# A change to a kernel

A Trainium2 kernel in Tile for eight cores. Each change is traced through the code before it is run; then its result is given, and at the end why.

## The inputs

From the reference program:

~~~python
kernel_name = 'mk_conv_attn_hybrid_d2_conv_nhwc256_r2_eed214'
~~~

The reference program's inputs, by name, type and shape, before any split over the cores:

~~~text
x: bfloat16 [4, 48, 48, 128]
L0_conv_sin: bfloat16 [48, 48, 16]
L0_conv_cos: bfloat16 [48, 48, 16]
L0_conv_mask: bfloat16 [8, 2304, 2304]
L0_conv_Wq: bfloat16 [128, 128]
L0_conv_bq: bfloat16 [128]
L0_conv_Wk: bfloat16 [128, 128]
L0_conv_bk: bfloat16 [128]
L0_conv_Wv: bfloat16 [128, 128]
L0_conv_bv: bfloat16 [128]
L0_conv_dw_w: bfloat16 [5, 5, 1, 128]
L0_conv_dw_b: bfloat16 [128]
L0_conv_Wo: bfloat16 [128, 128]
L0_conv_bo: bfloat16 [128]
L1_attn_Wq: bfloat16 [128, 128]
L1_attn_bq: bfloat16 [128]
L1_attn_Wk: bfloat16 [128, 128]
L1_attn_bk: bfloat16 [128]
L1_attn_Wv: bfloat16 [128, 128]
L1_attn_bv: bfloat16 [128]
L1_ffn_Wr: bfloat16 [128, 8]
L1_ffn_br: bfloat16 [8]
L1_ffn_W1: bfloat16 [8, 128, 256]
L1_ffn_b1: bfloat16 [8, 256]
L1_ffn_W2: bfloat16 [8, 256, 128]
L1_ffn_b2: bfloat16 [8, 128]
L1_ffn_gamma: bfloat16 [128]
L1_ffn_beta: bfloat16 [128]
~~~

## The kernel

This version passes the check below. Parts that the changes do not touch are left out, as marked.

~~~python
import concourse.bass as bass
import concourse.tile as tile
from concourse import mybir
from concourse.masks import make_identity
DT = mybir.dt
BF = DT.bfloat16
F32 = DT.float32
AF = mybir.ActivationFunctionType
ALU = mybir.AluOpType
AX = mybir.AxisListType
GROUPS = [list(range(8))]
NT = 2304
HS = 31
RT = 62
NTL = 38
NPAD = RT * NTL
NKP = 4
NQ = 5
PIECES = [(0, 2016), (2016, 2304)]
def input_shard_spec():
    ax = ("core_a", "core_b", "hbm")
    return {
        "L0_conv_mask": (ax, None, None),
        "L0_conv_Wq": (None, ax),
        "L0_conv_Wk": (None, ax),
        "L0_conv_bq": (ax,),
        "L0_conv_bk": (ax,),
        "L0_conv_Wv": (None, ax),
        "L0_conv_bv": (ax,),
        "L0_conv_dw_w": (None, None, None, ax),
        "L0_conv_dw_b": (ax,),
    }
def kernel(tc, ins, outs):
    nc = tc.nc
    pid = nc.partition_id()
    half = pid % 2
    bo = pid // 2
    x = ins["x"]
    xf = x[:, :, :, :].rearrange("b h w c -> (b h w) c")
    outf = outs[0][:, :, :, :].rearrange("b h w c -> (b h w) c")
    const = tc.sbuf_pool(name="const", bufs=1)
    cp = const.__enter__()
    dram = tc.tile_pool(name="dram", bufs=1, space=bass.MemoryType.DRAM)
    dp = dram.__enter__()
    def cct(shape, dtype, name):
        return cp.tile(shape, dtype, name=name)
    ident = cct([128, 128], BF, "ident")
    make_identity(nc, ident[:])
    identf = cct([128, 128], F32, "identf")
    nc.gpsimd.tensor_copy(identf[:], ident[:])
    ones = cct([128, 128], BF, "ones")
    nc.gpsimd.memset(ones[:], 1.0)
    onesf = cct([128, 128], F32, "onesf")
    nc.gpsimd.memset(onesf[:], 1.0)
    eps5 = cct([128, 1], F32, "eps5")
    nc.gpsimd.memset(eps5[:], 1e-5)
    KP = [cct([128, 2, NT], BF, f"kp{j}") for j in range(NKP)]
    Q = [cct([128, 2, 2, 32], BF, f"q{j}") for j in range(NQ)]
    VA = cct([128, 18, 4, 32], BF, "va")
    C = cct([128, NT], BF, "c")
    QX1 = cct([128, 2, NPAD], BF, "qx1")
    dm = cct([128, 2, 32], BF, "dm")
    Osb = cct([128, NPAD], BF, "osb")
    LPo = cct([128, NT], BF, "LPo")
    OT = cct([128, NT], BF, "OT")
    LT = cct([8, NT], BF, "LT")
    sendP = dp.tile([8, 16, NT], BF, name="sendP")
    sendO = [dp.tile([8, 16, n1 - n0], BF, name=f"sendO{j}") for j, (n0, n1) in enumerate(PIECES)]
    sendL = [dp.tile([8, n1 - n0], BF, name=f"sendL{j}") for j, (n0, n1) in enumerate(PIECES)]
    mask = ins["L0_conv_mask"]
    def load_kp(t):
        for h in range(2):
            m0 = t * RT + HS * h
            r = min(HS, NT - m0)
            if r > 0:
                for p in range(2):
# ... lines 77 to 104 stand in the diff
        def rot4(dst, src, eng):
            for s, f in ((0, 1.0), (1, 0.25)):
                eng.tensor_scalar_mul(dst[:, 0, s, :], src[:, s, :], f)
                d2 = dst[:, 1, s, :].rearrange("p (i two) -> p i two", two=2)
                s2 = src[:, s, :].rearrange("p (i two) -> p i two", two=2)
# ... lines 110 to 118 stand in the diff
        nc.vector.tensor_copy(BR[:, 3], brow[:, 3:4, :].to_broadcast([1, 8, 16]))
        bps = ps.tile([128, 4], F32, name="bps", tag="small")
        for k in range(4):
            nc.tensor.matmul(bps[:, k:k + 1], lhsT=BR[:, k].rearrange("p a b -> p (a b)"), rhs=ones[0:1, 0:1], start=True, stop=True)
# ... lines 123 to 159 stand in the diff
        ga = pp.tile([128, 2, 4], F32, name="ga")
        nc.vector.tensor_copy(ga[:].rearrange("p a b -> p (a b)"), gps[:])
        vr = pp.tile([128, 4], F32, name="vr")
# ... lines 163 to 261 stand in the diff
                    for s in range(2):
                        nc.sync.dma_start(out=sendP[2 * b + s, :, c * 1152:(c + 1) * 1152], in_=LPs[64 * c + 16 * b:64 * c + 16 * b + 16, :])
            with tc.collective(replica_groups=GROUPS, shared_outs=[LPo[:]], sems=1) as cc:
                (recv,) = cc.sems
                n = cc.remote_dma_broadcast_einops(LPo[:], sendP[:], remote_sem=recv, rearrange="R S c n -> S (R c) n")
                cc.wait_inc(recv, n, acquire=[LPo[:]])
        out.append(send)
        return out
    def exchange(j):
        n0, n1 = PIECES[j]
        for b in range(4):
            for s in range(2):
                nc.sync.dma_start(out=sendO[j][2 * b + s], in_=Osb[32 * b:32 * b + 16, n0:n1])
                nc.sync.dma_start(out=sendL[j][2 * b + s:2 * b + s + 1, :], in_=Osb[32 * b + 16:32 * b + 17, n0:n1])
        with tc.collective(replica_groups=GROUPS, shared_outs=[OT[:, n0:n1], LT[:, n0:n1]], sems=1) as cc:
            (recv,) = cc.sems
            n = cc.remote_dma_broadcast_einops(OT[:, n0:n1], sendO[j][:], remote_sem=recv, rearrange="R S c n -> S (R c) n")
            n += cc.remote_dma_broadcast_einops(LT[:, n0:n1], sendL[j][:], remote_sem=recv, rearrange="R S n -> S R n")
# ... lines 280 to 286 stand in the diff
        def build_q(t):
            nc.gpsimd.tensor_mul(Q[t % NQ][:], QX1[:, :, t * RT:t * RT + 32].unsqueeze(2).to_broadcast([128, 2, 2, 32]),
                                 dm[:].unsqueeze(1).to_broadcast([128, 2, 2, 32]))
        def s1_item(t, c):
            w = 512 if c < 4 else 256
            ns = nset(t)
            if c == 0:
                MX[t] = mp.tile([128, 2, 5], F32, name="mx")
            a = s1p.tile([128, 2, 512], F32, name="s1")
            for h in range(ns):
                for p in range(2):
                    nc.tensor.matmul(a[64 * p:64 * p + 64, h, 0:w], lhsT=Q[t % NQ][64 * h:64 * h + 64, p].rearrange("k b n -> k (b n)"),
                                     rhs=KP[t % NKP][64 * h:64 * h + 64, p, c * 512:c * 512 + w], start=True, stop=True)
            nc.vector.reduce_max(MX[t][:, 0:ns, c], a[:, 0:ns, 0:w], axis=AX.X)
            if c == 4:
                MR[t] = mp.tile([128, 2], BF, name="m2")
# ... lines 303 to 309 stand in the diff
            for h in range(ns):
                nc.sync.dma_start(out=Q[t % NQ][64 * h + 32:64 * h + 33].rearrange("o p b n -> o (p b n)"), in_=mr[h:h + 1, :])
        def st_item(t, k):
            ns = nset(t)
            if k == 0:
                P_[t] = ptp.tile([128, 2, 18, 4, 32], BF, name="P")
            nm = 4 if k < 4 else 2
            aa = [stp.tile([128, 4, 4, 32], F32, name="st") for _ in range(ns)]
            for j in range(nm):
                i = 4 * k + j
                for p in range(2):
                    for h in range(ns):
                        for u in range(2):
                            nc.tensor.matmul(aa[h][64 * u:64 * u + 64, j, 2 * p:2 * p + 2], lhsT=KP[t % NKP][64 * h:64 * h + 64, p, i * 128 + 64 * u:i * 128 + 64 * u + 64],
                                             rhs=Q[t % NQ][64 * h:64 * h + 64, p], start=True, stop=True)
            for h in range(ns):
# ... lines 326 to 363 stand in the diff
    def ct(shape, dtype, name):
        return lp_.tile(shape, dtype, name=name)
    XR = ct([128, 18, 128], F32, "xr")
    wo = ct([128, 128], BF, "wo")
    nc.gpsimd.dma_start(out=wo[:], in_=ins["L0_conv_Wo"][:, :])
    bor = ct([1, 128], BF, "bor")
    nc.gpsimd.dma_start(out=bor[:], in_=ins["L0_conv_bo"][:].unsqueeze(0))
    with tc.sbuf_pool(name="xrp", bufs=1) as pp, tc.psum_pool(name="xrps", bufs=2) as ps:
        xo = pp.tile([128, 18, 128], BF, name="xo")
        nc.gpsimd.dma_start(out=xo[:], in_=xf[bass.ds(bo * NT, NT), :].rearrange("(i p) c -> p i c", p=128))
        for g in range(6):
            pj = ps.tile([128, 3, 128], F32, name="pj4", tag="pj")
            for i in range(3):
                k = g * 3 + i
                nc.tensor.matmul(pj[:, i, :], lhsT=LPo[:, k * 128:(k + 1) * 128], rhs=wo[:], start=True, stop=False)
                nc.tensor.matmul(pj[:, i, :], lhsT=ones[0:1, :], rhs=bor[:], start=False, stop=False)
                nc.tensor.matmul(pj[:, i, :], lhsT=ident[:], rhs=xo[:, k, :], start=False, stop=True)
            nc.scalar.copy(XR[:, g * 3:(g + 1) * 3, :], pj[:])
    E8 = ct([8, 8, 16], BF, "E8")
    nc.gpsimd.tensor_copy(E8[:], ident[0:8, 0:8].unsqueeze(2).to_broadcast([8, 8, 16]))
    T = ct([128, 18, 128], F32, "T")
    tn = ct([128, 18, 128], BF, "tn")
    tnT = ct([128, NT], BF, "tnT")
    VB = ct([128, 18, 130], BF, "VB")
    QP = ct([128, 1152], BF, "QP")
    T2o = ct([128, 9, 128], F32, "T2o")
    def small_ln(pool, src, ntile, out_fn, eps, name):
        mvv = pool.tile([128, ntile, 2], F32, name=name + "mv")
        for i in range(ntile):
            stt = pool.tile([128, 6], F32, name=name + "st", tag=name + "st", bufs=4)
            nc.vector.bn_stats(stt[:], src[:, i, :])
            nc.vector.bn_aggr(mvv[:, i, :], stt[:])
        r = pool.tile([128, ntile], F32, name=name + "r")
        nc.scalar.activation(r[:], mvv[:, :, 1], AF.Ln, bias=eps[:])
        nc.scalar.activation(r[:], r[:], AF.Exp, scale=-0.5)
        nm = pool.tile([128, ntile], F32, name=name + "nm")
        nc.vector.tensor_mul(nm[:], mvv[:, :, 0], r[:])
        nc.vector.tensor_scalar_mul(nm[:], nm[:], -1.0)
        for i in range(ntile):
            out_fn(i, nm[:, i:i + 1], r[:, i:i + 1])
    with tc.sbuf_pool(name="p2", bufs=1) as pp, tc.psum_pool(name="p2ps", bufs=2) as ps:
        wqk = pp.tile([128, 3, 128], BF, name="wqk")
        nc.gpsimd.dma_start(out=wqk[:, 0, :], in_=ins["L1_attn_Wq"][:, :])
        nc.gpsimd.dma_start(out=wqk[:, 1, :], in_=ins["L1_attn_Wk"][:, :])
        nc.gpsimd.dma_start(out=wqk[:, 2, :], in_=ins["L1_attn_Wv"][:, :])
        brw = pp.tile([1, 2, 128], BF, name="brw")
        nc.gpsimd.dma_start(out=brw[:, 0, :], in_=ins["L1_attn_bq"][:].unsqueeze(0))
        nc.gpsimd.dma_start(out=brw[:, 1, :], in_=ins["L1_attn_bv"][:].unsqueeze(0))
        wT = pp.tile([128, 2, 128], BF, name="wT")
        tp = ps.tile([128, 2, 128], BF, name="tpw", tag="tp")
        for k in range(2):
            nc.tensor.transpose(tp[:, k, :], wqk[:, k, :], ident[:])
        nc.vector.tensor_copy(wT[:], tp[:])
        gp = ps.tile([128, 128], F32, name="gp", tag="mm")
        nc.tensor.matmul(gp[:], lhsT=wT[:, 0, :], rhs=wT[:, 1, :], start=True, stop=True)
        G = pp.tile([128, 128], BF, name="G")
        nc.vector.tensor_copy(G[:], gp[:])
        bq = pp.tile([128, 1], BF, name="bq")
        bp = ps.tile([128, 1], F32, name="bp", tag="mm")
        nc.tensor.matmul(bp[:], lhsT=brw[:, 0, :], rhs=ones[0:1, 0:1], start=True, stop=True)
        nc.vector.tensor_copy(bq[:], bp[:])
        bp2 = ps.tile([128, 1], F32, name="bp2", tag="mm")
        nc.tensor.matmul(bp2[:], lhsT=wT[:, 1, :], rhs=bq[:], start=True, stop=True)
        gcol = pp.tile([128, 1], F32, name="gcol")
        nc.vector.tensor_copy(gcol[:], bp2[:])
        bvp = ps.tile([128, 128], F32, name="bvp", tag="mm")
        nc.tensor.matmul(bvp[:], lhsT=ones[0:1, :], rhs=brw[:, 1, :], start=True, stop=True)
        bvb = pp.tile([128, 128], F32, name="bvb")
        nc.vector.tensor_copy(bvb[:], bvp[:])
        RL = pp.tile([8, NT], F32, name="RL")
        RB = pp.tile([8, NT], BF, name="RB")
        AT = pp.tile([128, NT], BF, name="AT")
        for g in range(6):
            sl = slice(g * 384, (g + 1) * 384)
            nc.scalar.activation(RL[:, sl], LT[:, sl], AF.Ln)
            nc.scalar.activation(RB[:, sl], RL[:, sl], AF.Exp, scale=-1.0)
            bc = ps.tile([128, 384], F32, name="bc", tag="mm")
            nc.tensor.matmul(bc[:], lhsT=E8[:].rearrange("p a b -> p (a b)"), rhs=RB[:, sl], start=True, stop=True)
            nc.vector.tensor_tensor(AT[:, sl], OT[:, sl], bc[:], ALU.mult)
            tt = ps.tile([128, 3, 128], F32, name="tt", tag="tt")
# ... lines 444 to 447 left out
        def ln1(i, nm, r):
            if i % 2 == 0:
                nc.scalar.activation(tn[:, i, :], T[:, i, :], AF.Identity, bias=nm, scale=r)
            else:
                nc.vector.tensor_scalar(tn[:, i, :], T[:, i, :], r, nm, ALU.mult, ALU.add)
        small_ln(pp, T, 18, ln1, eps5, "l1")
        for g in range(3):
            tp = ps.tile([128, 6, 128], BF, name="tp2", tag="tp")
            for i in range(6):
                nc.tensor.transpose(tp[:, i, :], tn[:, g * 6 + i, :], ident[:])
            nc.scalar.copy(tnT[:, g * 768:(g + 1) * 768], tp[:].rearrange("p a b -> p (a b)"))
        tnO = pp.tile([128, 1152], BF, name="tnO")
        nc.vector.tensor_copy(tnO[:], tnT[:, bass.ds(half * 1152, 1152)])
        for g in range(3):
            qp_ = ps.tile([128, 384], F32, name="qp", tag="mm")
# ... lines 463 to 465 left out
        for g in range(6):
            vp = ps.tile([128, 3, 128], F32, name="vp", tag="tt")
# ... lines 468 to 470 left out
            nc.scalar.copy(VB[:, g * 3:(g + 1) * 3, 0:128], vp[:])
        nc.gpsimd.tensor_add(T2o[:], T[:, bass.ds(half * 9, 9), :], bvb[:].unsqueeze(1).to_broadcast([128, 9, 128]))
    with tc.sbuf_pool(name="p3", bufs=2) as pp, tc.psum_pool(name="p3s1", bufs=2) as s1p, \
            tc.psum_pool(name="p3st", bufs=2) as stp, tc.psum_pool(name="p3pv", bufs=1) as pvp:
        for g in range(3):
            m = pp.tile([128, 3, 3], F32, name="m")
            for j in range(3):
                q = QP[:, (g * 3 + j) * 128:(g * 3 + j + 1) * 128]
                for c in range(2):
                    a = s1p.tile([128, 1024], F32, name="a")
                    for e in range(2):
                        c0 = c * 1024 + e * 512
                        nc.tensor.matmul(a[:, e * 512:(e + 1) * 512], lhsT=q, rhs=tnT[:, c0:c0 + 512], start=True, stop=True)
                    nc.vector.reduce_max(m[:, j, c:c + 1], a[:], axis=AX.X)
# ... lines 485 to 488 left out
            nc.vector.reduce_max(m[:, :, 2], a[:, 0:3, :], axis=AX.X)
            m2 = pp.tile([128, 3], F32, name="m2")
            nc.vector.reduce_max(m2[:], m[:], axis=AX.X)
            D = pp.tile([128, 3, 128], BF, name="D")
            for j in range(3):
                nc.vector.tensor_scalar(D[:, j, :], ident[:], m2[:, j:j + 1], -1.0, ALU.mult, ALU.mult)
            P = pp.tile([128, 18, 384], BF, name="P")
            pv = pvp.tile([128, 3, 130], F32, name="pv")
            for i in range(18):
                st = stp.tile([128, 384], F32, name="st")
                nc.tensor.matmul(st[:], lhsT=tnT[:, i * 128:(i + 1) * 128], rhs=QP[:, g * 384:(g + 1) * 384], start=True, stop=False)
                nc.tensor.matmul(st[:], lhsT=ones[:], rhs=D[:].rearrange("p a b -> p (a b)"), start=False, stop=True)
                nc.scalar.activation(P[:, i, :], st[:], AF.Exp)
                for j in range(3):
                    nc.tensor.matmul(pv[:, j, 0:129], lhsT=P[:, i, j * 128:(j + 1) * 128], rhs=VB[:, i, 0:129],
                                     start=(i == 0 and j == 0), stop=i == 17, skip_group_check=True)
            rl = pp.tile([128, 3, 1], F32, name="rl")
            nc.vector.reciprocal(rl[:], pv[:, :, 128:129])
            for j in range(3):
                nc.vector.scalar_tensor_tensor(T2o[:, g * 3 + j, :], pv[:, j, 0:128], rl[:, j, :], T2o[:, g * 3 + j, :], ALU.mult, ALU.add)
# ... lines 509 to 511 left out
    with tc.sbuf_pool(name="p4", bufs=1) as pp, tc.psum_pool(name="p4ps", bufs=2) as ps:
        W1 = pp.tile([128, 8, 256], BF, name="W1")
        nc.gpsimd.dma_start(out=W1[:], in_=ins["L1_ffn_W1"][:, :, :].rearrange("e d f -> d e f"))
        W2 = pp.tile([128, 8, 2, 128], BF, name="W2")
        nc.gpsimd.dma_start(out=W2[:], in_=ins["L1_ffn_W2"][:, :, :].rearrange("e (k p) d -> p e k d", p=128))
        b1r = pp.tile([16, 128], BF, name="b1r")
        nc.gpsimd.dma_start(out=b1r[:], in_=ins["L1_ffn_b1"][:, :].rearrange("e (k p) -> (e k) p", p=128))
        b2r = pp.tile([1, 8, 128], BF, name="b2r")
        nc.gpsimd.dma_start(out=b2r[:], in_=ins["L1_ffn_b2"][:, :].unsqueeze(0))
        gbr = pp.tile([1, 2, 128], BF, name="gbr")
        nc.gpsimd.dma_start(out=gbr[:, 0, :], in_=ins["L1_ffn_gamma"][:].unsqueeze(0))
        nc.gpsimd.dma_start(out=gbr[:, 1, :], in_=ins["L1_ffn_beta"][:].unsqueeze(0))
        wrb = pp.tile([128, 8], BF, name="wrb")
        nc.gpsimd.dma_start(out=wrb[:], in_=ins["L1_ffn_Wr"][:, :])
# ... lines 526 to 528 left out
        nc.gpsimd.dma_start(out=brb[:], in_=ins["L1_ffn_br"][:].unsqueeze(0))
        br = pp.tile([1, 8], F32, name="br")
        nc.gpsimd.tensor_copy(br[:], brb[:])
        b1p = ps.tile([128, 16], BF, name="b1p", tag="tp")
        nc.tensor.transpose(b1p[:], b1r[:], ident[0:16, 0:16])
        b1 = pp.tile([128, 8, 2], F32, name="b1")
        nc.vector.tensor_copy(b1[:].rearrange("p a b -> p (a b)"), b1p[:])
        gbp = ps.tile([128, 2, 128], F32, name="gbp", tag="mm")
# ... lines 537 to 540 left out
        def ln2(i, nm, r):
            if i % 2 == 0:
                nc.scalar.activation(u[:, i, :], T2o[:, i, :], AF.Identity, bias=nm, scale=r)
            else:
                nc.vector.tensor_scalar(u[:, i, :], T2o[:, i, :], r, nm, ALU.mult, ALU.add)
        small_ln(pp, T2o, 9, ln2, eps5, "l2")
        nc.vector.tensor_copy(ub[:], u[:])
        sp = ps.tile([128, 1], F32, name="sp", tag="mm")
# ... lines 549 to 557 left out
        for g in range(3):
            tp = ps.tile([128, 3, 128], BF, name="tp3", tag="tp")
            for i in range(3):
                nc.tensor.transpose(tp[:, i, :], ub[:, g * 3 + i, :], ident[:])
            nc.vector.tensor_copy(uT[:, g * 384:(g + 1) * 384], tp[:].rearrange("p a b -> p (a b)"))
        nc.gpsimd.tensor_add(T2o[:], T2o[:], gb[:, 1:2, :].to_broadcast([128, 9, 128]))
# ... lines 564 to 566 left out
        nc.vector.tensor_scalar_mul(m5[:, 0:4], m5[:, 0:4], 1.0 / NT)
        nc.vector.tensor_copy(m5[:, 4:5], m5[:, bass.ds(bo, 1)])
        lp = ps.tile([5, 8], F32, name="lp", tag="mm")
        nc.tensor.matmul(lp[:], lhsT=m5[:], rhs=wr[:], start=True, stop=False)
        nc.tensor.matmul(lp[:], lhsT=onesf[0:1, 0:5], rhs=br[:], start=False, stop=True)
        def softmax(src, np_, w, name, scale=None):
            mxx = pp.tile([np_, 1], F32, name=name + "m")
            nc.vector.reduce_max(mxx[:], src, axis=AX.X)
# ... lines 575 to 577 left out
            nc.scalar.activation(e[:], src, AF.Exp, bias=mxx[:], accum_out=s[:])
# ... lines 579 to 584 left out
        nc.vector.tensor_scalar(sel[:, 1:2], identf[0:5, 4:5], -float(NT), float(NT), ALU.mult, ALU.add)
        rp = ps.tile([1, 2, 8], F32, name="rp", tag="mm")
# ... lines 587 to 592 left out
        nc.vector.tensor_scalar(sc[:], sc[:], 1440.0, 1.0, ALU.mult, ALU.min)
# ... lines 594 to 599 left out
        wp = ps.tile([128, 2], F32, name="wp", tag="mm")
# ... lines 601 to 616 left out
        for g in range(3):
            for f in range(4):
                hp = ps.tile([128, 384], F32, name="hp", tag="hp")
                nc.tensor.matmul(hp[:], lhsT=W1s[:, f // 2, (f % 2) * 128:(f % 2 + 1) * 128], rhs=uT[:, g * 384:(g + 1) * 384], start=True, stop=True)
                nc.scalar.activation(HT[:, f, g * 384:(g + 1) * 384], hp[:], AF.Gelu, bias=b1s[:, f // 2, f % 2:f % 2 + 1])
        R = pp.tile([128, 9, 128], F32, name="R")
        for g in range(3):
            yp = ps.tile([128, 3, 128], F32, name="yp", tag="mm")
# ... lines 625 to 631 left out
        def ln3(i, nm, r):
            nc.vector.tensor_scalar(Z[:, i, :], R[:, i, :], r, nm, ALU.mult, ALU.add)
        small_ln(pp, R, 9, ln3, eps5, "l3")
        mine = pp.tile([128, 9, 128], BF, name="mine")
        nc.vector.tensor_mul(Z[:], Z[:], gb[:, 0:1, :].to_broadcast([128, 9, 128]))
# ... lines 637 to 642 left out
        for r in range(8):
            eng = nc.sync if r % 2 == 0 else nc.scalar
            eng.dma_start(out=outf[r * 1152:(r + 1) * 1152, :].rearrange("(i p) c -> p i c", p=128),
# ... lines 646 to 649 left out
~~~

## The check

Each version is built for the chip and then run in the instruction-level simulator with its race detector on. The run must end, and the outputs must be finite and agree with the reference within bounds. A version can fail by a data race, a semaphore race, a deadlock, NaN or inf, wrong values, a read of memory that it has not written, or a refusal by the build. The simulator fills memory that was never written with NaN and refuses most reads of bytes that still belong to an earlier tile. Tile gives a tile its slot at its first write; tiles of one tag take their slots in the order in which the code first writes them, while other ready work may be reordered; a deadlock over slots is found when the kernel is built.

## Change 1, to the kernel above

~~~diff
--- before.py
+++ after.py
@@ -77,28 +77,62 @@
                     nc.sync.dma_start(out=KP[t % NKP][64 * h + 33:64 * h + 33 + r, p, :], in_=mask[0, m0:m0 + r, :])
     pro = tc.sbuf_pool(name="pro", bufs=1)
     pp = pro.__enter__()
-    with tc.sbuf_pool(name="pro2", bufs=2) as pp2, tc.psum_pool(name="props", bufs=2) as ps:
+    with tc.sbuf_pool(name="pro2", bufs=2) as pp2, tc.psum_pool(name="props", bufs=1) as ps:
         xt = [pp2.tile([128, 18, 128], BF, name=f"xt{b}", bufs=1) for b in range(4)]
-        qs = [nc.sync, nc.scalar, nc.sync, nc.scalar]
-        for b in range(4):
-            qs[b].dma_start(out=xt[b][:], in_=xf[b * NT:(b + 1) * NT, :].rearrange("(p i) c -> p i c", i=18))
         sc2 = pp2.tile([128, 2, 18, 16], BF, name="sc2", bufs=1)
-        for k, nm in enumerate(("L0_conv_cos", "L0_conv_sin")):
-            nc.gpsimd.dma_start(out=sc2[:, k], in_=ins[nm][:, :, :].rearrange("h w d -> (h w) d").rearrange("(p i) d -> p i d", i=18))
         wsm = pp.tile([128, 2, 16], BF, name="wsm")
+        brow = pp.tile([1, 4, 16], BF, name="brow")
+        wvh = pp.tile([128, 16], BF, name="wvh")
+        dww = pp.tile([25, 16], BF, name="dww")
+        def load_x(b, eng):
+            eng.dma_start(out=xt[b][:], in_=xf[b * NT:(b + 1) * NT, :].rearrange("(p i) c -> p i c", i=18))
+        load_x(0, nc.sync)
+        load_x(1, nc.scalar)
         nc.scalar.dma_start(out=wsm[:, 0, :], in_=ins["L0_conv_Wq"][:, :])
         nc.scalar.dma_start(out=wsm[:, 1, :], in_=ins["L0_conv_Wk"][:, :])
-        brow = pp.tile([1, 4, 16], BF, name="brow")
+        for k, nm in enumerate(("L0_conv_cos", "L0_conv_sin")):
+            nc.sync.dma_start(out=sc2[:, k], in_=ins[nm][:, :, :].rearrange("h w d -> (h w) d").rearrange("(p i) d -> p i d", i=18))
+        load_x(2, nc.sync)
         for k, nm in enumerate(("L0_conv_bq", "L0_conv_bk", "L0_conv_bv", "L0_conv_dw_b")):
             nc.scalar.dma_start(out=brow[:, k, :], in_=ins[nm][:].unsqueeze(0))
-        wvh = pp.tile([128, 16], BF, name="wvh")
         nc.scalar.dma_start(out=wvh[:], in_=ins["L0_conv_Wv"][:, :])
-        dww = pp.tile([25, 16], BF, name="dww")
         nc.scalar.dma_start(out=dww[:], in_=ins["L0_conv_dw_w"][:, :, :, :].rearrange("a b o c -> (a b o) c"))
+        load_x(3, nc.scalar)
+        ONE2, NEG2 = 1.001956939697265625, -1.001956939697265625
+        def fill(eng, ap, v):
+            eng.memset(ap.bitcast(F32), v)
         WB = pp.tile([128, 2, 4, 2, 4, 16], BF, name="WB")
-        nc.gpsimd.memset(WB[:], 0.0)
+        fill(nc.vector, WB[:].rearrange("p a b c d e -> p (a b c d e)"), 0.0)
+        fill(nc.vector, KP[0][:].rearrange("p a b -> p (a b)"), NEG2)
+        fill(nc.vector, QX1[:].rearrange("p a b -> p (a b)"), ONE2)
+        for h in range(2):
+            nc.vector.memset(QX1[64 * h:64 * h + 32, :, NT - HS:], 0.0)
+        gm = pp.tile([128, 128], F32, name="gm")
+        nc.gpsimd.memset(gm[:], 0.25)
+        gmv = gm[:].rearrange("p (g f) -> p g f", f=4)
+        nc.gpsimd.affine_select(out=gmv, in_=gmv, compare_op=ALU.is_ge, fill=0.0, base=0,
+                                pattern=[[-4, 32], [0, 4]], channel_multiplier=1)
+        nc.gpsimd.affine_select(out=gmv, in_=gmv, compare_op=ALU.is_ge, fill=0.0, base=3,
+                                pattern=[[4, 32], [0, 4]], channel_multiplier=-1)
+        nc.gpsimd.memset(dm[:], 0.0)
+        dsum = pp.tile([128, 2], F32, name="dsum")
+        for h in range(2):
+            r = slice(64 * h, 64 * h + 32)
+            nc.vector.reduce_sum(dsum[r, :], ident[r, r].rearrange("p (b d) -> p b d", d=16), axis=AX.X)
+            nc.gpsimd.tensor_copy(dm[r, :, 0:HS], dsum[r, :].unsqueeze(2).to_broadcast([32, 2, HS]))
+            nc.gpsimd.tensor_copy(dm[64 * h + 32:64 * h + 64, :, 0:HS], ident[64 * h + 32:64 * h + 64, 64 * h + 33:64 * h + 64].unsqueeze(1).to_broadcast([32, 2, HS]))
+        for j in range(1, NKP):
+            fill(nc.gpsimd, KP[j][:].rearrange("p a b -> p (a b)"), NEG2)
+        fill(nc.gpsimd, VA[:].rearrange("p a b c -> p (a b c)"), 0.0)
+        nc.gpsimd.memset(VA[:, :, :, 16:17], 1.0)
         WVP = pp.tile([128, 4, 2, 4, 16], BF, name="WVP")
-        nc.gpsimd.memset(WVP[:], 0.0)
+        fill(nc.gpsimd, WVP[:].rearrange("p a b c d -> p (a b c d)"), 0.0)
+        VP = pp.tile([128, 53, 52], BF, name="VP")
+        fill(nc.gpsimd, VP[:].rearrange("p a b -> p (a b)"), 0.0)
+        for b in range(4):
+            nc.gpsimd.tensor_copy(WVP[:, b, :, b, :], wvh[:].unsqueeze(1).to_broadcast([128, 2, 16]))
+        dw8 = pp.tile([25, 8, 16], BF, name="dw8")
+        nc.gpsimd.tensor_copy(dw8[:], dww[:].unsqueeze(1).to_broadcast([25, 8, 16]))
         wr4 = pp.tile([128, 2, 2, 16], BF, name="wr4")
         BR = pp.tile([1, 4, 8, 16], BF, name="BR")
         br4 = pp.tile([1, 2, 2, 16], BF, name="br4")
@@ -110,9 +144,34 @@
                 eng.tensor_scalar_mul(d2[:, :, 0], s2[:, :, 1], -f)
                 eng.tensor_scalar_mul(d2[:, :, 1], s2[:, :, 0], f)
         rot4(wr4, wsm, nc.vector)
-        rot4(br4, brow, nc.vector)
         for b in range(4):
             nc.vector.tensor_copy(WB[:, :, b, :, b, :], wr4[:])
+        mv = pp.tile([128, 4, 2], F32, name="mv")
+        xT = [pp2.tile([128, 128, 18], BF, name=f"xT{b}", bufs=1) for b in range(4)]
+        CS = [pp2.tile([128, 128, 18], BF, name=f"CS{k}", bufs=1) for k in range(2)]
+        def batch_in(b):
+            st = pp2.tile([128, 6, 6], F32, name="st")
+            for g in range(3):
+                tp = ps.tile([128, 6, 128], BF, name="tp", tag="tp", bufs=4)
+                for i in range(6):
+                    nc.tensor.transpose(tp[:, i, :], xt[b][:, g * 6 + i, :], ident[:])
+                for s in range(2):
+                    nc.vector.bn_stats(st[:, g * 2 + s, :], tp[:, s * 3:(s + 1) * 3, :].rearrange("c i p -> c (i p)"))
+                nc.scalar.copy(xT[b][:, :, g * 6:(g + 1) * 6], tp[:].rearrange("c i p -> c p i"))
+            nc.vector.bn_aggr(mv[:, b, :], st[:].rearrange("p a b -> p (a b)"))
+        def tables(k):
+            sc8 = pp2.tile([128, 18, 8, 16], BF, name="sc8", bufs=1)
+            nc.vector.tensor_copy(sc8[:], sc2[:, k].unsqueeze(2).to_broadcast([128, 18, 8, 16]))
+            for g in range(3):
+                tp = ps.tile([128, 6, 128], BF, name="tp", tag="tp", bufs=4)
+                for i in range(6):
+                    nc.tensor.transpose(tp[:, i, :], sc8[:, g * 6 + i].rearrange("p a d -> p (a d)"), ident[:])
+                nc.scalar.copy(CS[k][:, :, g * 6:(g + 1) * 6], tp[:].rearrange("c i p -> c p i"))
+        batch_in(0)
+        tables(0)
+        batch_in(1)
+        tables(1)
+        rot4(br4, brow, nc.vector)
         for r in range(2):
             nc.vector.tensor_copy(BR[:, r].rearrange("p (s b) d -> p s b d", s=2), br4[:, r].unsqueeze(2).to_broadcast([1, 2, 4, 16]))
         nc.vector.tensor_copy(BR[:, 2], brow[:, 2:3, :].to_broadcast([1, 8, 16]))
@@ -123,37 +182,11 @@
         bcol = pp.tile([128, 5], F32, name="bcol")
         nc.vector.tensor_copy(bcol[:, 0:4], bps[:])
         nc.vector.tensor_add(bcol[:, 4:5], bcol[:, 2:3], bcol[:, 3:4])
-        CS = [pp2.tile([128, 128, 18], BF, name=f"CS{k}", bufs=1) for k in range(2)]
-        for k in range(2):
-            sc8 = pp2.tile([128, 18, 8, 16], BF, name="sc8")
-            nc.vector.tensor_copy(sc8[:], sc2[:, k].unsqueeze(2).to_broadcast([128, 18, 8, 16]))
-            for g in range(3):
-                tp = ps.tile([128, 6, 128], BF, name="tp", tag="tp")
-                for i in range(6):
-                    nc.tensor.transpose(tp[:, i, :], sc8[:, g * 6 + i].rearrange("p a d -> p (a d)"), ident[:])
-                nc.scalar.copy(CS[k][:, :, g * 6:(g + 1) * 6], tp[:].rearrange("c i p -> c p i"))
-        mv = pp.tile([128, 4, 2], F32, name="mv")
-        xT = [pp2.tile([128, 128, 18], BF, name=f"xT{b}", bufs=1) for b in range(4)]
-        for b in range(4):
-            st = pp2.tile([128, 6, 6], F32, name="st")
-            for g in range(3):
-                tp = ps.tile([128, 6, 128], BF, name="tp", tag="tp")
-                for i in range(6):
-                    nc.tensor.transpose(tp[:, i, :], xt[b][:, g * 6 + i, :], ident[:])
-                nc.scalar.copy(xT[b][:, :, g * 6:(g + 1) * 6], tp[:].rearrange("c i p -> c p i"))
-                for s in range(2):
-                    nc.vector.bn_stats(st[:, g * 2 + s, :], tp[:, s * 3:(s + 1) * 3, :].rearrange("c i p -> c (i p)"))
-            nc.vector.bn_aggr(mv[:, b, :], st[:].rearrange("p a b -> p (a b)"))
-        gm = pp.tile([128, 128], F32, name="gm")
-        nc.gpsimd.memset(gm[:], 0.25)
-        gmv = gm[:].rearrange("p (g f) -> p g f", f=4)
-        nc.gpsimd.affine_select(out=gmv, in_=gmv, compare_op=ALU.is_ge, fill=0.0, base=0,
-                                pattern=[[-4, 32], [0, 4]], channel_multiplier=1)
-        nc.gpsimd.affine_select(out=gmv, in_=gmv, compare_op=ALU.is_ge, fill=0.0, base=3,
-                                pattern=[[4, 32], [0, 4]], channel_multiplier=-1)
+        batch_in(2)
+        batch_in(3)
         me = pp.tile([128, 2, 4], F32, name="me")
+        nc.vector.tensor_mul(me[:, 1, :], mv[:, :, 0], mv[:, :, 0])
         nc.vector.tensor_copy(me[:, 0, :], mv[:, :, 0])
-        nc.vector.tensor_mul(me[:, 1, :], mv[:, :, 0], mv[:, :, 0])
         nc.vector.tensor_add(me[:, 1, :], me[:, 1, :], mv[:, :, 1])
         gps = ps.tile([128, 8], F32, name="gps", tag="small")
         nc.tensor.matmul(gps[:], lhsT=gm[:], rhs=me[:].rearrange("p a b -> p (a b)"), start=True, stop=True)
@@ -163,99 +196,87 @@
         nc.vector.tensor_mul(vr[:], ga[:, 0, :], ga[:, 0, :])
         nc.vector.tensor_sub(vr[:], ga[:, 1, :], vr[:])
         rs = pp.tile([128, 4], F32, name="rs")
-        nc.scalar.activation(rs[:], vr[:], AF.Ln, bias=eps5[:])
-        nc.scalar.activation(rs[:], rs[:], AF.Exp, scale=-0.5)
+        nc.gpsimd.tensor_scalar(rs[:], vr[:], 1e-5, -0.5, ALU.add, ALU.pow)
         nmr = pp.tile([128, 4], F32, name="nmr")
-        nc.vector.tensor_mul(nmr[:], ga[:, 0, :], rs[:])
-        nc.vector.tensor_scalar_mul(nmr[:], nmr[:], -1.0)
+        nc.vector.scalar_tensor_tensor(nmr[:], ga[:, 0, :], -1.0, rs[:], ALU.mult, ALU.mult)
         xn = pp.tile([128, 4, NT], BF, name="xn")
-        for b in range(4):
-            nc.vector.tensor_scalar(xn[:, b, :], xT[b][:].rearrange("c p i -> c (p i)"), rs[:, b:b + 1], nmr[:, b:b + 1], ALU.mult, ALU.add)
-        nc.gpsimd.memset(QX1[:, :, NT - HS:], 0.0)
-        for h in range(2):
-            nc.gpsimd.memset(QX1[64 * h + 32:64 * h + 64, :, :], 1.0)
+        for b in (3, 0, 1, 2):
+            xs = xT[b][:].rearrange("c p i -> c (p i)")
+            if b == 3:
+                nc.scalar.activation(xn[:, b, :], xs, AF.Identity, bias=nmr[:, b:b + 1], scale=rs[:, b:b + 1])
+            else:
+                nc.vector.tensor_scalar(xn[:, b, :], xs, rs[:, b:b + 1], nmr[:, b:b + 1], ALU.mult, ALU.add)
+        def spread(a, b, js):
+            for h in range(2):
+                for p in range(2):
+                    for j in js:
+                        nc.sync.dma_start(out=KP[j][64 * h:64 * h + 32, p, a:b], in_=C[64 + 32 * p:96 + 32 * p, a:b])
+        def spread_q(a, b):
+            for h in range(2):
+                e = min(b, NT - HS * h)
+                for p in range(2):
+                    nc.scalar.dma_start(out=QX1[64 * h:64 * h + 32, p, a:e], in_=C[32 * p:32 * p + 32, a + HS * h:e + HS * h])
+        load_kp(0)
         chunks = [(c * 512, min(512, NT - c * 512)) for c in range(5)]
         for c0, cw in chunks:
             ab = []
             for r in range(2):
-                pj = ps.tile([128, 512], F32, name=f"pj{r}", tag=f"pj{r}", bufs=1)
+                pj = ps.tile([128, 512], F32, name=f"pj{r}", tag=f"pj{r}")
                 for b in range(4):
                     nc.tensor.matmul(pj[:, 0:cw], lhsT=WB[:, r, b].rearrange("p a b d -> p (a b d)"), rhs=xn[:, b, c0:c0 + cw],
                                      start=b == 0, stop=b == 3)
                 t = pp2.tile([128, 512], F32, name=f"ab{r}")
                 nc.vector.scalar_tensor_tensor(t[:, 0:cw], pj[:, 0:cw], bcol[:, r:r + 1], CS[r][:].rearrange("c p i -> c (p i)")[:, c0:c0 + cw], ALU.add, ALU.mult)
                 ab.append(t)
-            nc.vector.tensor_add(C[:, c0:c0 + cw], ab[0][:, 0:cw], ab[1][:, 0:cw])
-        for p in range(2):
-            for h in range(2):
-                nc.scalar.dma_start(out=QX1[64 * h:64 * h + 32, p, 0:NT - HS * h], in_=C[32 * p:32 * p + 32, HS * h:NT])
-        for j in range(NKP):
-            for p in range(2):
-                for h in range(2):
-                    nc.sync.dma_start(out=KP[j][64 * h:64 * h + 32, p, :], in_=C[64 + 32 * p:96 + 32 * p, :])
-        for j in range(NKP):
-            for h in range(2):
-                nc.gpsimd.memset(KP[j][64 * h + 32:64 * h + 33], -1.0)
+            eng = nc.vector if c0 == 2048 else nc.gpsimd
+            eng.tensor_add(C[:, c0:c0 + cw], ab[0][:, 0:cw], ab[1][:, 0:cw])
+            if c0 == 1024:
+                spread(0, 1536, [0])
+                spread_q(0, 1500)
+        spread(1536, NT, [0])
+        spread_q(1500, NT)
+        for j in range(1, NKP):
             load_kp(j)
-        nc.gpsimd.memset(dm[:], 0.0)
-        dsum = pp.tile([128, 2], F32, name="dsum")
-        for h in range(2):
-            r = slice(64 * h, 64 * h + 32)
-            nc.vector.reduce_sum(dsum[r, :], ident[r, r].rearrange("p (b d) -> p b d", d=16), axis=AX.X)
-            nc.gpsimd.tensor_copy(dm[r, :, 0:HS], dsum[r, :].unsqueeze(2).to_broadcast([32, 2, HS]))
-            nc.gpsimd.tensor_copy(dm[64 * h + 32:64 * h + 64, :, 0:HS], ident[64 * h + 32:64 * h + 64, 64 * h + 33:64 * h + 64].unsqueeze(1).to_broadcast([32, 2, HS]))
-        nc.gpsimd.memset(VA[:], 0.0)
-        nc.gpsimd.memset(VA[:, :, :, 16:17], 1.0)
+            spread(0, NT, [j])
         for b in range(4):
-            pv = ps.tile([128, 18, 16], F32, name="pvv", tag="tp")
+            pv = ps.tile([128, 18, 16], F32, name="pvv", tag="tp", bufs=4)
             for i in range(18):
                 nc.tensor.matmul(pv[:, i, :], lhsT=xn[:, b, i * 128:(i + 1) * 128], rhs=wvh[:], start=True, stop=True)
             nc.scalar.copy(VA[:, :, b, 0:16], pv[:])
-        for b in range(4):
-            nc.gpsimd.tensor_copy(WVP[:, b, :, b, :], wvh[:].unsqueeze(1).to_broadcast([128, 2, 16]))
-        dw8 = pp.tile([25, 8, 16], BF, name="dw8")
-        nc.gpsimd.tensor_copy(dw8[:], dww[:].unsqueeze(1).to_broadcast([25, 8, 16]))
         wps = ps.tile([128, 32], BF, name="wps", tag="small")
         nc.tensor.transpose(wps[:, 0:25], dw8[:].rearrange("p a d -> p (a d)"), ident[0:25, 0:25])
         dwT = pp.tile([128, 6, 5], F32, name="dwT")
         nc.gpsimd.memset(dwT[:, 5, :], 0.0)
         nc.vector.tensor_copy(dwT[:, 0:5, :].rearrange("p a b -> p (a b)"), wps[:, 0:25])
         DG = pp.tile([128, 3, 5, 64], BF, name="DG")
+        LPs = pp.tile([128, 1152], BF, name="LPs")
+    def build_dg():
         for s in range(2):
             r = slice(64 * s, 64 * s + 64)
             for j in range(3):
                 nc.gpsimd.tensor_mul(DG[r, j], ident[r, 64 * s:64 * s + 64].unsqueeze(1).to_broadcast([64, 5, 64]),
                                      dwT[r, 2 * j + s, :].unsqueeze(2).to_broadcast([64, 5, 64]))
-        VP = pp.tile([128, 53, 52], BF, name="VP")
-        nc.gpsimd.memset(VP[:], 0.0)
-        LPs = pp.tile([128, 1152], BF, name="LPs")
-    def lepe_items(stp):
+    def lepe_items(pool):
         out = []
         for c in range(6):
-            box = []
-            def vproj(b, c=c, box=box):
-                if b == 0:
-                    box.append(stp.tile([128, 8, 48], F32, name="lv", tag="st"))
-                pj = box[0]
-                nc.tensor.matmul(pj[:].rearrange("p a b -> p (a b)"), lhsT=WVP[:, b].rearrange("p a b d -> p (a b d)"),
-                                 rhs=xn[:, b, c * 384:(c + 1) * 384], start=b == 0, stop=b == 3)
-                if b == 3:
-                    nc.scalar.activation(VP[0:64, 2 + c * 8:10 + c * 8, 2:50], pj[0:64], AF.Identity, bias=bcol[0:64, 2:3])
-                    nc.scalar.activation(VP[64:128, 1 + c * 8:9 + c * 8, 2:50], pj[64:128], AF.Identity, bias=bcol[64:128, 2:3])
-            out += [lambda b=b, f=vproj: f(b) for b in range(4)]
-        for q in range(3):
-            box = []
-            def conv(k, q=q, box=box):
-                if k == 0:
-                    box.append(stp.tile([128, 8, 48], F32, name="lc", tag="st"))
-                pj = box[0]
-                j, kx = divmod(k, 5)
-                for c in range(2):
-                    y0 = 24 * c + 8 * q + 2 * j
-                    nc.tensor.matmul(pj[64 * c:64 * c + 64], lhsT=DG[:, j, kx, :], rhs=VP[:, y0:y0 + 8, kx:kx + 48], start=k == 0, stop=k == 14)
-                if k == 14:
-                    nc.scalar.activation(LPs[:, q * 384:(q + 1) * 384], pj[:].rearrange("p a b -> p (a b)"), AF.Identity, bias=bcol[:, 4:5])
-            out += [lambda k=k, f=conv: f(k) for k in range(15)]
+            def vproj(c=c):
+                pj = pool.tile([128, 8, 48], F32, name="lv", tag="aux")
+                for b in range(4):
+                    nc.tensor.matmul(pj[:].rearrange("p a b -> p (a b)"), lhsT=WVP[:, b].rearrange("p a b d -> p (a b d)"),
+                                     rhs=xn[:, b, c * 384:(c + 1) * 384], start=b == 0, stop=b == 3)
+                nc.scalar.activation(VP[0:64, 2 + c * 8:10 + c * 8, 2:50], pj[0:64], AF.Identity, bias=bcol[0:64, 2:3])
+                nc.scalar.activation(VP[64:128, 1 + c * 8:9 + c * 8, 2:50], pj[64:128], AF.Identity, bias=bcol[64:128, 2:3])
+            out.append(vproj)
+        for q in range(12):
+            def conv(q=q):
+                pj = pool.tile([128, 2, 48], F32, name="lc", tag="aux")
+                for k in range(15):
+                    j, kx = divmod(k, 5)
+                    for c in range(2):
+                        y0 = 24 * c + 2 * q + 2 * j
+                        nc.tensor.matmul(pj[64 * c:64 * c + 64], lhsT=DG[:, j, kx, :], rhs=VP[:, y0:y0 + 2, kx:kx + 48], start=k == 0, stop=k == 14)
+                nc.scalar.activation(LPs[:, q * 96:(q + 1) * 96], pj[:].rearrange("p a b -> p (a b)"), AF.Identity, bias=bcol[:, 4:5])
+            out.append(conv)
         def send():
             for c in range(2):
                 for b in range(4):
@@ -280,7 +301,7 @@
             cc.wait_inc(recv, n, acquire=[OT[:, n0:n1], LT[:, n0:n1]])
     with tc.sbuf_pool(name="pt", bufs=2) as ptp, tc.sbuf_pool(name="mxp", bufs=4) as mp, \
             tc.psum_pool(name="s1", bufs=2) as s1p, tc.psum_pool(name="stp", bufs=3) as stp, \
-            tc.psum_pool(name="pvp", bufs=1) as pvp:
+            tc.psum_pool(name="auxp", bufs=1) as auxp:
         MX, MR, P_, PV_ = {}, {}, {}, {}
         def nset(t):
             return 2 if t * RT + HS < NT else 1
@@ -303,7 +324,7 @@
                 nc.vector.reduce_max(MR[t][:, 0:ns], MX[t][:, 0:ns], axis=AX.X)
         def tr_item(t):
             ns = nset(t)
-            tr = stp.tile([2, 128], F32, name="tr", tag="st")
+            tr = auxp.tile([2, 128], F32, name="tr", tag="aux")
             nc.tensor.matmul(tr[0:ns], lhsT=MR[t][:, 0:ns], rhs=ident[:], start=True, stop=True)
             mr = mp.tile([2, 128], BF, name="mr")
             nc.scalar.copy(mr[0:ns], tr[0:ns])
@@ -326,38 +347,40 @@
                 nc.scalar.activation(P_[t][:, h, 4 * k:4 * k + nm], aa[h][:, 0:nm], AF.Exp)
             if k == 4 and t + NKP < NTL:
                 load_kp(t + NKP)
-        def pv_item(t):
+        def pv_item(t, part):
             ns = nset(t)
-            pv = pvp.tile([128, 2, 32], F32, name="pv")
-            for i in range(18):
+            if part == 0:
+                PV_[t] = auxp.tile([128, 2, 32], F32, name="pv", tag="aux")
+            pv = PV_[t]
+            for i in range(9 * part, 9 * part + 9):
                 for b in range(4):
                     nc.tensor.matmul(pv[32 * b:32 * b + 32, 0:ns], lhsT=VA[:, i, b, :], rhs=P_[t][:, 0:ns, i, b, :], start=i == 0, stop=i == 17)
-            nc.scalar.copy(Osb[:, t * RT:t * RT + HS * ns].rearrange("p (s n) -> p s n", s=ns), pv[:, 0:ns, 0:HS])
-            if t in PIECE_AT:
-                exchange(PIECE_AT[t])
+            if part == 1:
+                nc.scalar.copy(Osb[:, t * RT:t * RT + HS * ns].rearrange("p (s n) -> p s n", s=ns), pv[:, 0:ns, 0:HS])
+                if t in PIECE_AT:
+                    exchange(PIECE_AT[t])
         PIECE_AT = {-(-n1 // RT) - 1: j for j, (n0, n1) in enumerate(PIECES)}
         LAG = 2
         build_q(0)
         build_q(1)
-        lep = lepe_items(stp)
+        build_q(2)
+        build_dg()
+        lep = lepe_items(auxp)
         with tc.manual_schedule(engines={mybir.EngineType.PE}):
             for t in range(NTL + LAG + 1):
-                if t + 2 < NTL:
+                if 0 < t and t + 2 < NTL:
                     build_q(t + 2)
                 for c in range(5):
                     if t < NTL:
                         s1_item(t, c)
                     if LAG <= t < NTL + LAG:
                         st_item(t - LAG, c)
-                    if c == 1:
-                        if t >= LAG + 1:
-                            pv_item(t - LAG - 1)
-                        if 1 <= t <= NTL:
-                            tr_item(t - 1)
-                        if t >= 3:
-                            for _ in range(4):
-                                if lep:
-                                    lep.pop(0)()
+                    if c == 0 and t >= 3 and lep:
+                        lep.pop(0)()
+                    if c == 1 and 1 <= t <= NTL:
+                        tr_item(t - 1)
+                    if c in (2, 3) and t >= LAG + 1:
+                        pv_item(t - LAG - 1, c - 2)
     pro.__exit__(None, None, None)
     late = tc.sbuf_pool(name="late", bufs=1)
     lp_ = late.__enter__()
~~~

### Trace

1. The diff, hunk by hunk.
 - Setup: pool `props` goes to `bufs=1`. Loads are reordered, and cos/sin move from `nc.gpsimd` to `nc.sync`. `fill` writes bf16 buffers through an F32 bitcast (WB, KP, QX1, VA, WVP, VP). gm, dm, WVP and dw8 move earlier.
 - `batch_in` and `tables` become functions on tag `tp`, `bufs=4`. `rot4(br4…)` moves later.
 - The two me writes are swapped.
 - rs comes from a gpsimd add and pow, and nmr from one fused op. xn batch 3 goes to ScalarE. C, KP and QX1 spreads are split, and the `-1.0` and `1.0` row memsets are removed. LePE is cut into 6 + 12 items + send on tag `aux`.
 - Pool `pvp` becomes `auxp`; `tr` takes tag `aux`; `pv_item` is split in two. `build_q(2)` moves ahead of the loop, and the DG build becomes `build_dg`, called just before it.

2. PSUM banks in `props`. `tp` is 6·128·2 = 1536 B, one bank, four slots. `small`, `pj0` and `pj1` take one each, so 7 banks of 8. `pvv` is 18·16·4 = 1152 B under `tp`. In the main phase, s1 is 2·512·4 = 4096 B, two banks, twice = 4; `st` is 3; `aux` is 1; the total is 8. Both fit.

3. Can the single `aux` slot lock up? For t = 3: c=0 runs `lep.pop(0)()`, a vproj that evacuates inside the item; c=1 runs `tr_item(2)`; c=2 allocates pv; c=3 finishes it and copies to Osb. No aux tile is created between the parts, because s1 and st have their own pools. At t = 40, c=2 and c=3 run `pv_item(37)`. Each tile's reader needs only earlier PE work, so no cycle arises.

4. LePE items: 6 + 12 + 1 = 19, popped at t = 3 to 21. The first exchange is at `-(-2016 // 62) - 1` = 32, so send precedes it. The last conv has y0 at most 24 + 22 + 4 = 50, and rows 50:52 lie inside VP's 53. LPs reaches 12·96 = 1152. Each vproj keeps its four-matmul accumulation in order. DG is written by `build_dg` on GpSimd before conv reads it, as a tracked dependency.

5. The spreads. After the chunk at 1024, C holds 0:1536. `spread_q(0, 1500)` with h=1 reads 31:1531, inside that. The second call reads 1531:2304 for h=1 and writes 1500:2273. For h=0 it writes up to 2304, over the zeros that start at 2273. Columns 2304:2356 stay zero. All KP rows 0-31 and 64-95 are covered in two parts for j=0 and one for j=1..3. No gap appears.

6. DMA dtype. cos/sin now come by `nc.sync` into the bf16 `sc2`. The Trainium skill's page on DMA says a cast during DMA needs the GpSimd path. `xf`, `mask` and Wq already reach bf16 tiles through sync and scalar, so those inputs are bf16. The dtype of cos and sin does not stand in the kernel's lines; the input list gives bfloat16.

7. Statistics. `rs` is (vr + 1e-5)^-0.5, the same as the Ln/Exp pair. `nmr` is -mean·rs. All operands are SBUF, legal for GpSimd. The me swap only reorders independent writes: row 1 is squared, then gains the variance.

8. The F32 fills. For zero, the bitcast is harmless, and each element count is even: WB 1024, VA 2304, VP 2756. For non-zero values the fp32 word must hold the same bf16 in both halves. bf16 1.0 is 0x3F80, so the word needed is 0x3F803F80, whose fraction field is 0x3F80 = 16256, giving 1 + 16256/8388608 = 1.0019378662109375. The code has `ONE2, NEG2 = 1.001956939697265625, -1.001956939697265625`. Its fraction is 0.001953125 + 0.000003814697265625, which is 16384 + 32 = 16416 units = 0x4020. The word is therefore 0x3F804020.

9. What do the halves hold? The high half is 0x3F80 = 1.0. The low half is 0x4020: exponent 128, mantissa 0x20/128 = 0.25, hence 2·1.25 = 2.5. Low halves are the even elements, so QX1 holds 2.5, 1.0, 2.5, 1.0, … For NEG2 the word is 0xBF804020: KP holds +2.5 at even columns and -1.0 at odd ones.

10. Do those values survive? In KP, rows 0-31 per half are overwritten by `spread`, and rows 33 up by `load_kp` (`64 * h + 33`). Row 64h+32 has no later writer: the removed line was `nc.gpsimd.memset(KP[j][64 * h + 32:64 * h + 33], -1.0)`. It stays 2.5 / -1.0. In QX1, the DMAs write only rows 64h to 64h+31, and the zero memset covers only those rows. Rows 64h+32 to 64h+63 keep 2.5 / 1.0; the old `memset(..., 1.0)` is gone.

11. Effect. In `s1_item`, Q row 64h+32 is zero, since dm there is `ident[32, 33:64]` = 0. Mask rows give QX1·dm, so with t·62 even, each even query n gets its mask multiplied by 2.5. Then the DMA of mr puts the row's maximum m in Q row 64h+32, and `st_item` adds KP row times m: even keys get s + 2.5m, odd keys s - m. The exponent should be s - m for every key.

12. Does the normalisation cancel this? VA column 16 sums P over keys, so a shift common to all keys cancels. This shift differs by 3.5m between even and odd keys, so even keys are weighted by e^(3.5m) too much. The mask scaling on even queries does not cancel either. OT·1/LT is wrong for nearly every query unless m is near zero and the mask negligible.

13. Finite or not? Exponents reach 3.5m; fp32 exp overflows only for m above about 25. The 0.25-scaled query product on normalised inputs should stay well under that, so P stays finite. All memory read is written, so no NaN fill enters.

14. Weighing. Schedule, banks, slots and coverage hold. The fill constant is certain on every schedule: it corrupts the max-subtraction row and the mask rows, and the error reaches T, L1 attention and the output. Remaining doubts are that diffuse attention could hide it under the bounds, or that a large m could overflow. The forecast is finite but wrong values.

Verdict before the run: it gives wrong values (chance of passing: 12 in 100).

### Result

The version was refused by the build.

~~~text
AssertionError: tensor_scalar on nc.gpsimd: op0=add and op1=pow must each be one of bypass, add, subtract, mult, max, min, is_equal, is_gt, is_ge, is_le, is_lt, the Pool engine's TENSOR_SCALAR op set (neuron-cc: NCC_IXCG966 "Instruction engine check failed (Pool)"; a bit-vector op pair is a Vector-engine-only form there, NCC_IBIR766). not_equal and the bit-vector ops run on nc.vector.tensor_scalar; divide, pow, mod and abs_max on neither engine's tensor_scalar
~~~

## Trying a fix

The message refuses a `tensor_scalar` on `nc.gpsimd` whose op0 is add and op1 is pow, since pow is outside the Pool set. The changed line is `nc.gpsimd.tensor_scalar(rs[:], vr[:], 1e-5, -0.5, ALU.add, ALU.pow)`; step 7 called it legal because its operands are in SBUF. The message excludes pow on `nc.vector` too, so moving it there would not help. A repair must supply (vr + 1e-5)^-0.5 otherwise: the Ln and Exp pair with `eps5`, which `small_ln` uses, does so, and the fused `nmr` stays. The refusal hides the fault of steps 8 to 12: `ONE2` encodes 0x3F804020. Equal halves 0x3F80 need 1 + 16256/8388608 = 1.0019378662109375, and `NEG2` needs its negative. No other printed line uses pow.

~~~diff
--- before.py
+++ after.py
@@ -99,5 +99,5 @@
         nc.scalar.dma_start(out=dww[:], in_=ins["L0_conv_dw_w"][:, :, :, :].rearrange("a b o c -> (a b o) c"))
         load_x(3, nc.scalar)
-        ONE2, NEG2 = 1.001956939697265625, -1.001956939697265625
+        ONE2, NEG2 = 1.0019378662109375, -1.0019378662109375
         def fill(eng, ap, v):
             eng.memset(ap.bitcast(F32), v)
@@ -197,5 +197,6 @@
         nc.vector.tensor_sub(vr[:], ga[:, 1, :], vr[:])
         rs = pp.tile([128, 4], F32, name="rs")
-        nc.gpsimd.tensor_scalar(rs[:], vr[:], 1e-5, -0.5, ALU.add, ALU.pow)
+        nc.scalar.activation(rs[:], vr[:], AF.Ln, bias=eps5[:])
+        nc.scalar.activation(rs[:], rs[:], AF.Exp, scale=-0.5)
         nmr = pp.tile([128, 4], F32, name="nmr")
         nc.vector.scalar_tensor_tensor(nmr[:], ga[:, 0, :], -1.0, rs[:], ALU.mult, ALU.mult)
~~~

ScalarE takes Ln and Exp, so the refused op pair is gone, and `rs` has the value that the fused `nmr` expects. Both bf16 halves of each filled word now hold 1.0 or -1.0, as the removed memsets gave. PSUM use stays at 7 banks, then 8, and no tile is added. What remains is a fault in later lines that the refusal hid, such as slot order on `aux` or the split spreads; the trace found none there. Chance of passing: 82 in 100.

The patched version produced NaN or inf.

~~~text
concourse.bass_interp.WorkerFailure: Worker process crashed during simulation: 1 (exit code 1), 2 (exit code 1), 3 (exit code 1), 4 (exit code 1), 5 (exit code 1), 6 (exit code 1), 7 (exit code 1), 8 (exit code 1)
Worker 1 raised bass_rust.NonfiniteError: dt.float32@st_761_set:[[512, 128], [1, 512]]_acted has 31679 nonfinite elements, 48.33831787109375%
(The other workers' errors are in this exception's `raised`, and on stderr.)
~~~

### A second try, on top of the first

The run shows the refusal of pow gone, but the first try's second edit fell short for `NEG2`. Negating an fp32 word flips only its top bit, so -1.0019378662109375 is 0xBF803F80: odd columns of row 64h+32 in `KP` hold -1.0, even columns +1.0. In `st_item` even keys then get s + m, so Exp can overflow. The message fits: `st_761` has 65536 elements; even keys with 31 of 32 query columns make 31744, close to its 31679. The word must be 0xBF80BF80, whose fraction field 0xBF80 is 49024, and 49024/8388608 = 0.0058441162109375. `ONE2` is right at 0x3F803F80, and the other fills are zero. Correcting the constant mends all four `KP` fills at once.

~~~diff
--- before.py
+++ after.py
@@ -99,5 +99,5 @@
         nc.scalar.dma_start(out=dww[:], in_=ins["L0_conv_dw_w"][:, :, :, :].rearrange("a b o c -> (a b o) c"))
         load_x(3, nc.scalar)
-        ONE2, NEG2 = 1.0019378662109375, -1.0019378662109375
+        ONE2, NEG2 = 1.0019378662109375, -1.0058441162109375
         def fill(eng, ap, v):
             eng.memset(ap.bitcast(F32), v)
~~~

Both halves of each `NEG2` word become 0xBF80, so row 64h+32 subtracts the maximum from even and odd keys alike, as the removed memset of -1.0 did, and Exp stays near or below one. The value is exact in fp32. Counts and space do not change. The remaining risk is a fault later in the loop or in the exchanges that the overflow hid; the near match of the element count makes this cause strong. Chance of passing: 91 in 100.

The patched version passed the check.

The first patched run shows that the Ln and Exp pair clears the refusal, and the passing version differs from that one in `NEG2` alone; the edit to `ONE2` was never run by itself. The patched version was not run on a chip. It cures the refusal and the fill fault. It gives up the GpSimd power for `rs` and keeps the fused `nmr`. The first try's "`NEG2` needs its negative" is false: the fraction differs, 49024 against 16256. So "now hold 1.0 or -1.0" was false for `KP`. A bf16 memset of -1.0 inside `fill` would serve too.

## Why change 1 failed

The deciding rule comes from the message: both ops of a `tensor_scalar` on the Pool must come from its listed set, and the form of this instruction on the Vector engine lacks pow as well. The kernel before the change kept clear of it by using `AF.Ln` and `AF.Exp` on ScalarE.

The second fault has its own rule. An fp32 word that stands for two bf16 values needs the whole 16-bit pattern in both halves, sign bit included. Before the change, bf16 memsets of 1.0 and -1.0 wrote each element by itself, so no packed word was needed.

On a chip. The build refuses this version, so no program exists and nothing reaches a chip.

The trace in hindsight. Step 7 went wrong. It said "All operands are SBUF, legal for GpSimd". That tests the memory and takes for granted that the Pool's `tensor_scalar` accepts `ALU.pow`. The line itself names engine, instruction and both ops, so a check against the op set would have ended the forecast there. Step 14 then ranked a wrong-value fault first, although a refusal precedes every run.

Steps 8 to 10 recount correctly: the low half holds 2.5, and nothing overwrites it in `KP` row 64h+32 or in the upper rows of `QX1`. Step 8 worked out the word for 1.0 only. The word for -1.0 is not its negation, and the first try fell into that gap.

Step 13 held that the exponents stay small. The first patched run speaks against it: even keys got s + m with s at most about m, so an overflow above about 88 needs m above about 44. The failing version adds 2.5m to those keys, so it would likely have overflowed as well, had it been built.

To carry over. When a change moves arithmetic to `nc.gpsimd.tensor_scalar`, check each ALU op against that instruction's op set on that engine, besides the operands' memory; pow is in neither engine's `tensor_scalar` set. When a fill packs two bf16 values into one fp32 word, work out both halves for each value, because negating the word changes the sign of the high half alone.
